# Query/key plane buffering, weight-load timing and fill pacing in the interleaved projection and attention schedule

A Trainium2 kernel in Tile, reviewed for correctness before it was run.

## The reference

~~~python
import numpy as np
import jax
import jax.numpy as jnp
def _softmax(x, axis=-1):
    return jax.nn.softmax(x, axis=axis)
def _gelu(x):
    return jax.nn.gelu(x, approximate=True)
def _silu(x):
    return jax.nn.silu(x)
def _sigmoid(x):
    return jax.nn.sigmoid(x)
def _layernorm(x, axis=-1, eps=1e-05):
    m = jnp.mean(x, axis=axis, keepdims=True)
    v = jnp.var(x, axis=axis, keepdims=True)
    return (x - m) / jnp.sqrt(v + eps)
def _scatter_add(tgt, idx, src, axis=0):
    return tgt.at[idx].add(src)
def _segment_sum(src, seg, n):
    return jax.ops.segment_sum(src, seg, n)
kernel_name = 'mk_gnn_preln_d1_gnn_r8_733625'
def setup_inputs(seed: int=0):
    np.random.seed(seed)
    _w = jnp.asarray
    def _rec_inputs():
        import jax
        import jax.numpy as jnp
        _gk = jax.random.key(seed)
        x = -0.0005963 + 1.001 * jax.random.normal(jax.random.fold_in(_gk, 1), (384, 1024), jnp.float32)
        _s = jax.random.randint(jax.random.fold_in(_gk, 2), (3072,), 0, 384, jnp.int32)
        _d = jax.random.randint(jax.random.fold_in(_gk, 3), (3072,), 0, 384, jnp.int32)
        _loop = jnp.arange(384, dtype=jnp.int32)
        src = jnp.concatenate([_s, _d, _loop])
        dst = jnp.concatenate([_d, _s, _loop])
        _o = jnp.argsort(dst, stable=True)
        src = src[_o]
        dst = dst[_o]
        edge_type_5 = jax.random.randint(jax.random.fold_in(_gk, 12), (6528,), 0, 5, jnp.int32)
        return (x, src, dst, edge_type_5)
    x, src, dst, edge_type_5 = _rec_inputs()
    def _L0_gnn_setup():
        import jax, jax.numpy as jnp
        import numpy as np
        N = 384
        E = 12288
        IN_F = 1024
        OUT_F = 1024
        H = 16
        D = OUT_F // H
        NUM_ETYPES = 4
        def _build_mask(edge_index, edge_type, edge_type_weights, dtype):
            src, dst = (edge_index[0], edge_index[1])
            w = jax.nn.softplus(edge_type_weights)
            mask = jnp.full((N, N), -jnp.inf, dtype=dtype)
            mask = mask.at[src, dst].set(w[edge_type - 1])
            diag = jnp.diagonal(mask)
            idx = jnp.arange(N)
            mask = mask.at[idx, idx].set(jnp.where(jnp.isneginf(diag), w[3], diag))
            return mask
        key = jax.random.key(seed)
        ks = jax.random.split(key, 20)
        p = lambda k, shape: jax.random.normal(k, shape, dtype=jnp.float32) * 0.02
        return {'x': jax.random.normal(ks[0], (N, IN_F), dtype=jnp.float32), 'edge_index': jax.random.randint(ks[1], (2, E), 0, N), 'edge_type': jax.random.randint(ks[2], (E,), 1, NUM_ETYPES + 1), 'edge_type_weights': jnp.ones((NUM_ETYPES,), jnp.float32) + 0.1 * jax.random.normal(ks[3], (NUM_ETYPES,), dtype=jnp.float32), 'wq': p(ks[4], (OUT_F, IN_F)), 'bq': p(ks[5], (OUT_F,)), 'wk': p(ks[6], (OUT_F, IN_F)), 'bk': p(ks[7], (OUT_F,)), 'wv': p(ks[8], (OUT_F, IN_F)), 'bv': p(ks[9], (OUT_F,)), 'wiq': p(ks[10], (OUT_F, OUT_F)), 'biq': p(ks[11], (OUT_F,)), 'wik': p(ks[12], (OUT_F, OUT_F)), 'bik': p(ks[13], (OUT_F,)), 'wiv': p(ks[14], (OUT_F, OUT_F)), 'biv': p(ks[15], (OUT_F,)), 'wo': p(ks[16], (OUT_F, OUT_F)), 'bo': p(ks[17], (OUT_F,))}
    _L0_gnn_all = _L0_gnn_setup()
    _L0_gnn_in = {k: v for k, v in _L0_gnn_all.items() if k in ('edge_type_weights', 'wq', 'bq', 'wk', 'bk', 'wv', 'bv', 'wiq', 'biq', 'wik', 'bik', 'wiv', 'biv', 'wo', 'bo')}
    del _L0_gnn_all
    return {'x': x, 'src': src, 'dst': dst, 'edge_type_5': edge_type_5, 'L0_gnn_edge_type_weights': _L0_gnn_in['edge_type_weights'], 'L0_gnn_wq': _L0_gnn_in['wq'], 'L0_gnn_bq': _L0_gnn_in['bq'], 'L0_gnn_wk': _L0_gnn_in['wk'], 'L0_gnn_bk': _L0_gnn_in['bk'], 'L0_gnn_wv': _L0_gnn_in['wv'], 'L0_gnn_bv': _L0_gnn_in['bv'], 'L0_gnn_wiq': _L0_gnn_in['wiq'], 'L0_gnn_biq': _L0_gnn_in['biq'], 'L0_gnn_wik': _L0_gnn_in['wik'], 'L0_gnn_bik': _L0_gnn_in['bik'], 'L0_gnn_wiv': _L0_gnn_in['wiv'], 'L0_gnn_biv': _L0_gnn_in['biv'], 'L0_gnn_wo': _L0_gnn_in['wo'], 'L0_gnn_bo': _L0_gnn_in['bo']}
def reference(x, src, dst, edge_type_5, L0_gnn_edge_type_weights, L0_gnn_wq, L0_gnn_bq, L0_gnn_wk, L0_gnn_bk, L0_gnn_wv, L0_gnn_bv, L0_gnn_wiq, L0_gnn_biq, L0_gnn_wik, L0_gnn_bik, L0_gnn_wiv, L0_gnn_biv, L0_gnn_wo, L0_gnn_bo):
    import jax
    import jax.numpy as jnp
    def _L0_gnn_ref(x, edge_index, edge_type, edge_type_weights, wq, bq, wk, bk, wv, bv, wiq, biq, wik, bik, wiv, biv, wo, bo):
        import jax, jax.numpy as jnp
        import numpy as np
        N = 384
        E = 12288
        IN_F = 1024
        OUT_F = 1024
        H = 16
        D = OUT_F // H
        NUM_ETYPES = 4
        def _build_mask(edge_index, edge_type, edge_type_weights, dtype):
            src, dst = (edge_index[0], edge_index[1])
            w = jax.nn.softplus(edge_type_weights)
            mask = jnp.full((N, N), -jnp.inf, dtype=dtype)
            mask = mask.at[src, dst].set(w[edge_type - 1])
            diag = jnp.diagonal(mask)
            idx = jnp.arange(N)
            mask = mask.at[idx, idx].set(jnp.where(jnp.isneginf(diag), w[3], diag))
            return mask
        q = x @ wq.T + bq
        k = x @ wk.T + bk
        v = x @ wv.T + bv
        q2 = (q @ wiq.T + biq).reshape(N, H, D).transpose(1, 0, 2)
        k2 = (k @ wik.T + bik).reshape(N, H, D).transpose(1, 0, 2)
        v2 = (v @ wiv.T + biv).reshape(N, H, D).transpose(1, 0, 2)
        mask = _build_mask(edge_index, edge_type, edge_type_weights, x.dtype)
        scale = 1.0 / np.sqrt(D).astype(np.float32)
        scores = jnp.einsum('hnd,hmd->hnm', q2, k2) * scale + mask[None]
        attn = jax.nn.softmax(scores, axis=-1)
        out = jnp.einsum('hnm,hmd->hnd', attn, v2)
        out = out.transpose(1, 0, 2).reshape(N, OUT_F)
        return out @ wo.T + bo
    edge_index = jnp.stack([src, dst])
    h = jnp.maximum(_layernorm(x, axis=-1), 0.0)
    x = x + _L0_gnn_ref(h, edge_index, edge_type_5, L0_gnn_edge_type_weights, L0_gnn_wq, L0_gnn_bq, L0_gnn_wk, L0_gnn_bk, L0_gnn_wv, L0_gnn_bv, L0_gnn_wiq, L0_gnn_biq, L0_gnn_wik, L0_gnn_bik, L0_gnn_wiv, L0_gnn_biv, L0_gnn_wo, L0_gnn_bo)
    return x
_drawn_inputs = setup_inputs
def setup_inputs(seed=0):
    import zlib
    import numpy as np
    out = dict(_drawn_inputs(seed))
    spreads = {}
    factors = {'L0_gnn_edge_type_weights': 61.398,
     'L0_gnn_wq': 8.0,
     'L0_gnn_bq': 8.0,
     'L0_gnn_wk': 8.0,
     'L0_gnn_bk': 64.0,
     'L0_gnn_bv': 7.187,
     'L0_gnn_wiq': 8.0,
     'L0_gnn_biq': 35.58,
     'L0_gnn_wik': 8.0,
     'L0_gnn_bik': 64.0,
     'L0_gnn_biv': 4.526,
     'L0_gnn_bo': 2.887}
    for name, (base, spread) in spreads.items():
        noise = np.random.default_rng([zlib.crc32(name.encode()), seed]).standard_normal(out[name].shape)
        drawn = base * np.exp(spread * noise) if base else spread * noise
        out[name] = jnp.asarray(drawn.astype(out[name].dtype))
    for name, factor in factors.items():
        out[name] = (out[name] * factor).astype(out[name].dtype)
    return out
~~~

## The kernel before

This version deadlocked:

~~~text
DeadlockException: Deadlock detected!
Tile raw_2693 (needed by I-2694, InstDMACopy from kernel.py::62) is waiting for a slot of tag 'raw' (without tag= or offset=, a tile's tag is its name) of pool 'wpool' (bufs=4); all of that tag's slots are held by raw_2403, raw_2460, raw_2549, raw_2636.
Tile iq_2690 (needed by I-2691, InstActivation from kernel.py::660) is waiting for a slot of tag 'qp' of pool 'work' (bufs=2); all of that tag's slots are held by iq_2400, iq_2546.
Tile s_2790 (needed by I-2792, InstMatmult from kernel.py::795) is waiting for a slot of tag 's' (without tag= or offset=, a tile's tag is its name) of pool 'psum' (bufs=4); all of that tag's slots are held by s_2671, s_2736, s_2737, s_2789.
If the tiles on a line above must be live at the same time, raise bufs= for their tag or give some of them another tag.
  line 973, in kernel: with tile.TileContext(nc) as tc:
~~~

Parts that the change does not touch are left out, as marked.

~~~python
from contextlib import ExitStack
import concourse.bass as bass
import concourse.tile as tile
from concourse import mybir
from concourse.masks import make_identity
from concourse._compat import with_exitstack
F32 = mybir.dt.float32
F32R = mybir.dt.float32r
I32 = mybir.dt.int32
F16 = mybir.dt.float16
PSC = 32768.0
HSC = 1024.0
BF16 = mybir.dt.bfloat16
AF = mybir.ActivationFunctionType
OP = mybir.AluOpType
AX = mybir.AxisListType
N, D, NT, KT, NP = 384, 1024, 3, 8, 8
E = 6528
EC = E // 128
CELLS = N * N
EPS = 1e-5
@with_exitstack
def gnn_kernel(ctx: ExitStack, tc: tile.TileContext, x, edges, erows, etw, wq, wk, wv, wiq, wik, wiv, wo,
               bcol, bo, out):
    nc = tc.nc
    const = ctx.enter_context(tc.tile_pool(name="const", bufs=1))
    big = ctx.enter_context(tc.tile_pool(name="big", bufs=1))
    wpool = ctx.enter_context(tc.tile_pool(name="wpool", bufs=4))
    work = ctx.enter_context(tc.tile_pool(name="work", bufs=2))
    psum = ctx.enter_context(tc.tile_pool(name="psum", bufs=2, space=bass.MemoryType.PSUM))
    dram = ctx.enter_context(tc.tile_pool(name="dram", bufs=1, space=bass.MemoryType.DRAM))
    ctx.enter_context(tc.manual_schedule())
    EB = 6
    NTAB, RNG = 3, EC // 3
    JI = [0, 1, 3, 5, 8, 11, 14, RNG]
    WARM, H0 = (24, 2, 0), 4
    DETECTS = (0, 3, 6, 2, 2, 2, 4, 4, 4, 2, 2, 2, 2, 2, 2, 2)
    def bank(tag):
        return psum.tile([128, 512], F32, tag=tag, name=tag, bufs={"g": 3, "s": 4}.get(tag, 1))
    def gtile(tag):
        return big.tile([128, 2, KT, N], F32R, tag=tag, name=tag)
    chunks = [("v", m) for m in range(8)] + [("q", m) for m in range(8)]
    chunks += [("iv", k) for k in range(8)] + [("k", m) for m in range(8)]
    for p in range(8):
        chunks += [("iq", p), ("ik", p)]
    chunks += [("o", k) for k in range(8)]
    W = {"v": wv, "q": wq, "k": wk, "iq": wiq, "ik": wik, "iv": wiv, "o": wo}
    raw, whl = {}, {}
    now = [-1]
    steps = {}
    def soon(n, f):
        if now[0] < 0 or n < 0:
            f()
        else:
            steps.setdefault(now[0] + n, []).append(f)
    NCH = len(chunks)
    def load(w):
# ... lines 58 to 60 left out
        raw[w] = wpool.tile([128, D], F32, tag="raw", name="raw", bufs=4)
        nc.sync.dma_start(raw[w], W[n][m])
    def weight_scale(w):
        return {"iv": u_iv, "iq": u_w, "o": u_o, "k": u_k}.get(chunks[w][0])
    def split_hi(w, dst=None, dve=False, parts=1):
        if w >= NCH:
            return
        if dst is None:
            t = wpool.tile([128, 2, D], F32R, tag="whl", name="whl", bufs=4)
            dst = t.rearrange("p a n -> p (a n)")
        sc = weight_scale(w)
        if sc is not None:
            dst = dst.bitcast(F16)
        whl[w] = dst[:, 0:D], dst[:, D:2 * D]
        hi = whl[w][0]
        if sc is not None:
            if dve:
                nc.vector.tensor_scalar(hi, raw[w], sc, None, op0=OP.mult)
            else:
                for j in range(parts):
                    c = slice(j * D // parts, (j + 1) * D // parts)
                    soon(j if parts > 1 else -1, lambda c=c: nc.scalar.activation(hi[:, c], raw[w][:, c], AF.Copy, scale=sc))
        elif dve:
            nc.vector.tensor_copy(hi, raw[w])
        else:
            for j in range(parts):
                c = slice(j * D // parts, (j + 1) * D // parts)
                soon(j if parts > 1 else -1, lambda c=c: nc.scalar.activation(hi[:, c], raw[w][:, c], AF.Copy))
    def lo_pieces(w, c=0):
        if w < NCH and c < D:
            hi, lo = (a[:, c:c + D // 4] for a in whl[w])
            nc.gpsimd.tensor_tensor(lo, raw[w][:, c:c + D // 4], hi.bitcast(F32), OP.subtract)
            soon(1, lambda: lo_pieces(w, c + D // 4))
    def lo_half(w, c):
        hi, lo = (a[:, c] for a in whl[w])
        nc.vector.scalar_tensor_tensor(lo, raw[w][:, c], weight_scale(w), hi, op0=OP.mult, op1=OP.subtract)
    def split_lo(w, eng=None):
        if w < NCH:
            hi, lo = whl[w]
            sc = weight_scale(w)
            if sc is not None:
                nc.vector.scalar_tensor_tensor(lo, raw[w], sc, hi, op0=OP.mult, op1=OP.subtract)
            else:
                (eng or nc.vector).tensor_tensor(lo, raw[w], hi.bitcast(F32), OP.subtract)
    scan = big.tile([128, 3, D], F32, tag="g4", name="scan")
    SCANS = [("iv", i + 3, i + 5, i) for i in range(8)] + [("k", i + 11, i + 13, i) for i in range(8)]
    SCANS += [("iq", i + 16, i + 18, i) for i in range(8)]
    SCANS += [("ik", i + 23, i + 25 - (i > 3), i) for i in range(8)] + [("o", i + 27, i + 29, i) for i in range(8)]
    SCANS.sort(key=lambda c: c[1])
    SROW = {"iv": 1, "k": 2, "iq": 1, "ik": 2, "o": 1}
    def home(n, at):
        return 2 if at > 24 else 1 if n == "iq" and 16 <= at < 22 else 0
    def scan_buf(i):
        h = home(*SCANS[i][:2])
        return (scan if h == 0 else vF3 if h == 1 else qF3)[:, sum(home(*c[:2]) == h for c in SCANS[:i]) % 3, :]
    def scan_load(w):
        for i, (n, at, _, k) in enumerate(SCANS):
            if at == w:
                nc.sync.dma_start(scan_buf(i), W[n][k])
    def scan_sum(w):
        for i, (n, _, at, k) in enumerate(SCANS):
            if at == w:
                x = scan_buf(i)
                nc.scalar.activation(x, x, AF.Square if n in ("k", "iq", "ik") else AF.Abs,
                                     accum_out=l1[:, SROW[n], k:k + 1])
    def exponent(t):
# ... lines 127 to 141 left out
    def bound_max(w):
        if bound_of(w):
            i, t, _, sq = bound_of(w)
            nc.vector.tensor_reduce(t, l1[:, i, :], axis=AX.X, op=OP.add if sq else OP.max)
    def bound(w):
        _, t, u, sq = bound_of(w)
        ps = bank("g")
        nc.tensor.transpose(ps[:, :128], t.to_broadcast([128, 128]), ident)
        (root_power if sq else power)(t, u, ps[:, :128])
    def bias_max():
        for i, c in enumerate((8, 24, 32)):
# ... lines 153 to 170 left out
    ert = work.tile([128, N], F32, tag="e", name="er", bufs=EB)
# ... lines 172 to 174 left out
    nc.sync.dma_start(er, erows)
    load(0)
    ed = const.tile([128, 3 * EC], I32, name="ed")
    nc.sync.dma_start(ed, edges)
    load(1)
    bc = const.tile([128, 48], F32, name="bc")
    nc.sync.dma_start(bc, bcol)
    ew = const.tile([128, 4], F32, name="ew")
    nc.sync.dma_start(ew, etw.partition_broadcast(128))
    ident = const.tile([128, 128], F32, name="ident")
    make_identity(nc, ident)
    upper = const.tile([128, 128], F32, name="upper")
    small = const.tile([128, 78], F32, name="small")
# ... lines 188 to 195 left out
    l1 = const.tile([128, 3, 8], F32, name="l1")
    nc.vector.memset(epsc, EPS / 4)
    nc.scalar.activation(sq, epsc, AF.Sqrt)
    edge = const.tile([128, 4, EC], F32, name="edge")
# ... lines 200 to 202 left out
    tabs = [dram.tile([CELLS + 128, 1], F32, name=f"tab{g}") for g in range(NTAB)]
    ma = const.tile([128, NT, N], F32, name="ma")
    krow = dram.tile([EC, 128], F32, name="krow")
    zero = work.tile([128, N], F32, tag="e", name="zero", bufs=EB)
    mbt = {}
    def mask_consts():
        nc.gpsimd.memset(upper, 1.0)
        nc.gpsimd.affine_select(upper, upper, pattern=[[1, 128]], compare_op=OP.is_gt, fill=0.0, base=0,
                                channel_multiplier=-1)
        nc.gpsimd.iota(dump.bitcast(I32), pattern=[[0, 1]], base=CELLS, channel_multiplier=1)
        nc.gpsimd.tensor_copy(w8[:, 8:9], dump.bitcast(I32))
        nc.gpsimd.memset(zero, 0.0)
    def mask_fill():
        nc.gpsimd.memset(ma, -3.0e38)
        for j in range(NT):
            nc.gpsimd.tensor_scalar(ma[:, j, j * 128:(j + 1) * 128], ident, 3.0e38, -3.0e38, op0=OP.mult, op1=OP.add)
    def table_clear(g):
        nc.sync.dma_start(tabs[g][:CELLS, :].rearrange("(j p m) o -> p j (m o)", p=128, m=N),
                          zero[:, None, :].to_broadcast([128, NT, N]))
    def mask_floats():
        nc.gpsimd.tensor_copy(ed.bitcast(F32), ed)
    def mask_keys():
        nc.gpsimd.tensor_scalar(tmpe[:, 0, :], tmpe[:, 0, :], float(N), None, op0=OP.mult)
        nc.gpsimd.tensor_tensor(key, tmpe[:, 0, :], tmpe[:, 1, :], OP.add)
    def softplus_a():
        nc.vector.tensor_scalar(w8[:, 0:4], ew, 0.0, None, op0=OP.max)
        nc.vector.scalar_tensor_tensor(w8[:, 4:8], ew, -1.0, ew, op0=OP.mult, op1=OP.min)
    def softplus_b():
        nc.scalar.activation(w8[:, 4:8], w8[:, 4:8], AF.Exp)
        nc.scalar.activation(w8[:, 4:8], w8[:, 4:8], AF.Ln, bias=1.0)
        nc.scalar.activation(sq, epsc, AF.Exp)
    def softplus_c():
        nc.vector.tensor_tensor(w8[:, 4:8], w8[:, 4:8], w8[:, 0:4], OP.add)
        nc.vector.tensor_scalar(w8[:, 4:8], w8[:, 4:8], 8.0, 1.0e-37, op0=OP.mult, op1=OP.max)
    def mask_values():
        t, ty = tmpe[:, 0, :], tmpe[:, 2, :]
        nc.gpsimd.tensor_scalar(val, ty, 0.0, w8[:, 7:8], op0=OP.is_equal, op1=OP.mult)
        for i in range(4):
            nc.gpsimd.tensor_scalar(t, ty, float(i + 1), w8[:, 4 + i:5 + i], op0=OP.is_equal, op1=OP.mult)
            nc.gpsimd.tensor_tensor(val, val, t, OP.add)
    krt = work.tile([128, N], F32, tag="e", name="kr", bufs=EB)
    kf = ert[:, :2 * EC]
    def key_rows():
        nc.gpsimd.tensor_copy(kf, er)
        nc.gpsimd.tensor_scalar(kf[:, :EC], kf[:, :EC], float(N), None, op0=OP.mult)
        nc.gpsimd.tensor_tensor(krt[:, :EC], kf[:, :EC], kf[:, EC:], OP.add)
        nc.sync.dma_start(krow.rearrange("c j -> (c j)").rearrange("(p e) -> p e", p=128), krt[:, :EC])
    rows = {}
    PA = 6
    sc_order = [r * RNG + j for j in range(RNG) for r in range(NTAB)]
    def parts(g):
        return [(r * RNG + g * PA, min(r * RNG + (g + 1) * PA, (r + 1) * RNG)) for r in range(NTAB)]
    krv = {}
    def key_load(g, s):
        if s == 0:
            t = work.tile([128, 2, NT, N], F32, tag="pt", name="rows")
            krv[g] = t.rearrange("p a k n -> p (a k n)")
        c0, c1 = parts(g)[s]
        dst = krv[g][:, s * PA * 128:(s * PA + c1 - c0) * 128]
        for c in range(c0, c1):
            rows[c] = krv[g][:, (s * PA + c - c0) * 128:(s * PA + c - c0 + 1) * 128]
        nc.sync.dma_start(dst, krow[c0:c1, :].rearrange("c j -> (c j)").partition_broadcast(128))
    def mask_base():
        for j in range(NT):
            d = work.tile([128, N], F32, tag="e", name="d", bufs=EB)
            nc.gpsimd.tensor_tensor(d[:, :128], ident, w8[:, 7:8].to_broadcast([128, 128]), OP.mult)
            blk = ma[:, j, j * 128:(j + 1) * 128]
            nc.gpsimd.tensor_tensor(blk, blk, d[:, :128], OP.add)
    def mask_detect(c):
        junk = work.tile([128, 128], mybir.dt.bfloat16, tag="junk", name="junk", bufs=2)
        nc.vector.scalar_tensor_tensor(junk, rows[c], key[:, c:c + 1], upper,
                                       op0=OP.is_equal, op1=OP.mult, accum_out=cnt[:, c:c + 1])
    def mask_index(j0, j1):
        k, n, i, t0 = (a.rearrange("p (r j) -> p r j", r=NTAB)[:, :, j0:j1] for a in (key, cnt, idx, tmpe[:, 0, :]))
        nc.vector.scalar_tensor_tensor(t0, n, 2.0 * CELLS, k, op0=OP.mult, op1=OP.add)
        nc.vector.tensor_scalar(i, t0, w8[:, 8:9], None, op0=OP.min)
    def mask_scatter(i):
        c = sc_order[i]
        nc.gpsimd.indirect_dma_start(out=tabs[c // RNG],
                                     out_offset=bass.IndirectOffsetOnAxis(ap=idx[:, c:c + 1], axis=0),
                                     in_=val[:, c:c + 1], in_offset=None)
    def mask_load(g):
        assert nsc[0] == EC
        if g % 2 == 0:
            mbt["t"] = work.tile([128, 2, NT, N], F32, tag="pt", name="mbs")
        mbt[g] = mbt["t"][:, g % 2, :, :]
        nc.gpsimd.dma_start(mbt[g], tabs[g][:CELLS, :].rearrange("(j p m) o -> p j (m o)", p=128, m=N))
    def mask_select(g):
        nc.vector.copy_predicated(ma, mbt[g].bitcast(I32), mbt[g])
    hT = gtile("g1")
    lnt = work.tile([128, N], F32, tag="e", name="lnt", bufs=EB)
    var, negm, root, vq, inv, rstd = (lnt[:, c:c + NT] for c in (4, 8, 12, 16, 20, 24))
    var = lnt[:, 1:2 * NT:2]
    rrow = work.tile([128, N], F32, tag="qp", name="rrow")
    def ln_bn(t, h):
        nc.vector.bn_stats(lnt[:, 30 + 12 * t + 6 * h:36 + 12 * t + 6 * h], xt[t][:, h * 512:(h + 1) * 512])
    def ln_mean(t):
        nc.vector.bn_aggr(lnt[:, 2 * t:2 * t + 2],
                          lnt[:, 30 + 12 * t:42 + 12 * t].rearrange("p (a b) -> p a b", a=2))
        if t < 2:
            nc.scalar.mul(negm[:, t:t + 1], lnt[:, 2 * t:2 * t + 1], -1.0)
    def ln_root():
        nc.scalar.activation(root, var, AF.Sqrt, bias=epsc, scale=0.25)
        nc.scalar.activation(vq, var, AF.Identity, bias=epsc, scale=0.25)
    def ln_rstd():
        nc.vector.reciprocal(inv, root)
        nc.vector.tensor_tensor(inv, inv, vq, OP.mult)
        nc.vector.tensor_tensor(root, root, inv, OP.add)
        nc.vector.reciprocal(rstd, root)
    def ln_row():
        ps = bank("s")
        for t in range(NT):
            nc.tensor.transpose(ps[:, t * 128:(t + 1) * 128], rstd[:, t:t + 1].to_broadcast([128, 128]), ident)
        nc.scalar.activation(rrow, ps[:, :N], AF.Copy)
    def ln_sub(t, c0, c1, eng):
        src, dst = xt[t][:, c0:c1], xn[t][:, c0:c1]
        if eng is nc.scalar:
            nc.scalar.activation(dst, src, AF.Identity, bias=negm[:, t:t + 1])
        elif eng is nc.gpsimd:
            nc.gpsimd.tensor_tensor(dst, src, lnt[:, 2 * t:2 * t + 1].to_broadcast([128, c1 - c0]), OP.subtract)
        else:
            nc.vector.tensor_scalar(dst, src, lnt[:, 2 * t:2 * t + 1], None, op0=OP.subtract)
    def ln_transpose(t):
        pss = []
        for half in range(2):
            ps = bank("s" if t < 2 else "ga"[half])
            for j in range(4):
                k = half * 4 + j
                nc.tensor.transpose(ps[:, j * 128:(j + 1) * 128], xn[t][:, k * 128:(k + 1) * 128], ident)
            pss.append(ps)
        return pss
    def ln_hi(t, half, ps, eng=None):
        hi = hT[:, 0, half * 4:half * 4 + 4, t * 128:(t + 1) * 128]
        if eng is None:
            nc.scalar.activation(hi, ps.rearrange("p (k n) -> p k n", k=4), AF.Relu)
        else:
            eng.tensor_scalar(hi, ps.rearrange("p (k n) -> p k n", k=4), 0.0, None, op0=OP.max)
    def ln_lo(t, half, ps):
        hi = hT[:, 0, half * 4:half * 4 + 4, t * 128:(t + 1) * 128]
        lo = hT[:, 1, half * 4:half * 4 + 4, t * 128:(t + 1) * 128]
        nc.vector.scalar_tensor_tensor(lo, ps.rearrange("p (k n) -> p k n", k=4), 0.0, hi.bitcast(F32),
                                       op0=OP.max, op1=OP.subtract)
    def warm(n):
        for i in range(n):
            ps = bank("g")
            nc.tensor.transpose(ps[:, :128], ident, ident)
    mask_consts()
    warm(WARM[0])
    ln_bn(0, 0)
    ln_bn(0, 1)
    ln_mean(0)
    ln_sub(0, 0, 512, nc.scalar)
    ln_sub(0, 512, D, nc.gpsimd)
    p0 = ln_transpose(0)
    warm(WARM[1])
    ln_bn(1, 0)
    ln_bn(1, 1)
    ln_mean(1)
    ln_sub(1, 0, 512, nc.scalar)
    ln_sub(1, 512, D, nc.gpsimd)
    ln_hi(0, 0, p0[0])
    ln_hi(0, 1, p0[1])
    key_rows()
    load(2)
    load(3)
    for s in range(NTAB):
        key_load(0, s)
    ln_bn(2, 0)
    ln_bn(2, 1)
    ln_mean(2)
    ln_sub(2, 0, 512, nc.vector)
    ln_sub(2, 512, D, nc.vector)
    p1 = ln_transpose(1)
    warm(WARM[2])
    ln_hi(1, 0, p1[0])
    ln_hi(1, 1, p1[1])
    p2 = ln_transpose(2)
    t0 = wpool.tile([128, 2, D], F32R, tag="whl", name="whl", bufs=4)
    whl[0] = (t0[:, 0, :], t0[:, 1, :])
    nc.vector.tensor_copy(t0[:, 0, 0:512], raw[0][:, 0:512])
    nc.scalar.activation(t0[:, 0, 512:D], raw[0][:, 512:D], AF.Copy)
    for c in (slice(0, 512), slice(512, D)):
        nc.gpsimd.tensor_tensor(t0[:, 1, c], raw[0][:, c], t0[:, 0, c].bitcast(F32), OP.subtract)
    load(4)
    ln_hi(2, 0, p2[0], nc.vector)
    ln_hi(2, 1, p2[1])
# ... lines 389 to 406 left out
    def colmm(ps, w, src, k):
        hi, lo = whl[w]
        a, b = src[k] if isinstance(src, list) else (src[:, 0, k, :], src[:, 1, k, :])
        mm3(ps[:, :N], hi[:, k * 128:(k + 1) * 128], lo[:, k * 128:(k + 1) * 128], a, b, k == 0, k == KT - 1)
    def evac(ps, hi, lo, bias):
        nc.scalar.activation(hi, ps[:, :N], AF.Identity, bias=bias)
        if lo is not None:
            after(lambda: nc.vector.scalar_tensor_tensor(lo, ps[:, :N], bias, hi.bitcast(F32), op0=OP.add,
                                                         op1=OP.subtract))
    def after(f):
        if now[0] < 0:
            f()
        else:
            later.append(f)
    def evac_k(ps, hi, lo, bias):
        f = work.tile([128, N], F32, tag="e", name="f", bufs=EB)
        nc.scalar.activation(f, ps[:, :N], AF.Identity, bias=bias, scale=s_k)
        nc.scalar.activation(hi, f, AF.Copy)
        post.append(lambda: nc.vector.tensor_tensor(lo, f, hi.bitcast(F32), OP.subtract))
    def evac_f(ps, dst, m, bias):
        f = work.tile([128, N], F32, tag="e", name="f", bufs=EB)
        nc.vector.tensor_tensor(f, ps[:, :N], rrow, OP.mult)
        nc.scalar.activation(dst[:, m, :], f, AF.Identity, bias=bias)
        nc.scalar.activation(f, dst[:, m, :], AF.Square if dst is qF else AF.Abs, accum_out=l1[:, 0, m:m + 1])
    def planes_of(k, dst, src, u):
        if 0 <= k < KT:
            nc.scalar.activation(dst[:, 0, k, :], src[:, k, :], AF.Copy, scale=u)
            post.append(lambda: nc.vector.scalar_tensor_tensor(dst[:, 1, k, :], src[:, k, :], u, dst[:, 0, k, :],
                                                               op0=OP.mult, op1=OP.subtract))
    w = 0
# ... lines 437 to 442 left out
    def slot_head(w):
# ... lines 444 to 455 left out
        h_planes(w)
        load(w + 5)
        scan_load(w)
    def bounds(w):
# ... lines 460 to 478 left out
    def proj(src, dst, bidx, extra=None):
        nonlocal w
        for m in range(8):
            slot_head(w)
            ps = bank("g")
            if w == 0:
                al = (0, N)
                for a, b, ks, (n0, n1) in ((0, 0, range(KT), (0, 256)), (0, 0, range(KT), (256, N)),
                                           (1, 0, range(4), al), (0, 1, range(4), al), (1, 0, range(4, KT), al),
                                           (0, 1, range(4, KT), al)):
                    for k in ks:
                        nc.tensor.matmul(ps[:, n0:n1], whl[0][a][:, k * 128:(k + 1) * 128], src[:, b, k, n0:n1],
                                         start=(a == b == k == n0 == 0), stop=(b == 1 and k == KT - 1))
            else:
                for k in range(KT):
                    colmm(ps, w, src, k)
# ... lines 495 to 501 left out
            if bidx != 1:
                pend.append(lambda ps=ps, m=m: evac_f(ps, dst, m, bc[:, bidx * 8 + m:bidx * 8 + m + 1]))
            else:
                pend.append(lambda ps=ps, m=m: evac_k(ps, dst[:, 0, m, :], dst[:, 1, m, :],
                                                      bc[:, bidx * 8 + m:bidx * 8 + m + 1]))
            if extra:
                extra(m)
            w += 1
    hk = [work.tile([128, 2, N], F16, tag="pl", name="hk", bufs=8) for _ in range(KT)]
    hs = {}
    def h_planes(w):
        k, s = divmod(w - H0, 2)
        if s == 0 and 0 <= k < KT:
            hs[k] = work.tile([128, N], F32, tag="e", name="hs", bufs=EB)
            nc.vector.tensor_tensor(hs[k], hT[:, 0, k, :].bitcast(F32), hT[:, 1, k, :].bitcast(F32), OP.add)
        if s == 1 and 0 <= k < KT:
            nc.vector.scalar_tensor_tensor(hs[k], hs[k], HSC, rrow, op0=OP.mult, op1=OP.mult)
        if s == 0 and 0 <= k - 1 < KT:
            f = hs.pop(k - 1)
# ... lines 521 to 538 left out
    res = big.tile([128, NT, D], F32, tag="g5", name="res")
    xb = [res[:, t, :] for t in range(NT)]
    bob = {}
    def residual(k):
        if k == 0:
            for j in range(2):
                bob[j] = work.tile([128, 512], F32, tag="aof", name="bot", bufs=3)
# ... lines 546 to 565 left out
            if nsc[0] < EC:
                mask_scatter(nsc[0])
                nsc[0] += 1
    def staged(tag):
        g = gtile(tag).rearrange("p a k n -> p (a k n)")
        f = g.bitcast(F32)[:, 0:KT * N]
        return f, f.rearrange("p (k n) -> p k n", k=KT), \
            g.bitcast(F16)[:, 2 * KT * N:].rearrange("p (a k n) -> p a k n", a=2, k=KT)
    f, vF, vT = staged("g2")
    vF3 = f.rearrange("p (c n) -> p c n", c=3)
    proj(hT, vF, 2, extra_v)
    f, qF, qT = staged("g3")
    qF3 = f.rearrange("p (c n) -> p c n", c=3)
    proj(hT, qF, 0, extra_q)
    accs = [bank("ssssag"[i]) for i in range(6)]
    for k in range(8):
        slot_head(w)
        hi, lo = whl[w]
        for t in range(NT):
            for h in range(2):
                mm3(accs[t * 2 + h], vT[:, 0, k, t * 128:(t + 1) * 128], vT[:, 1, k, t * 128:(t + 1) * 128],
                    hi[:, h * 512:(h + 1) * 512], lo[:, h * 512:(h + 1) * 512], k == 0, k == KT - 1)
        bounds(w)
        detects(2)
        scatters(2)
        if k == 0:
            mask_base()
        w += 1
    vhl = None
    def v2_early():
        tv = work.tile([128, 512], F32, tag="aof", name="tv", bufs=3)
        nc.scalar.activation(tv, accs[5], AF.Copy)
        accs[5] = tv
    def v2_max(i):
        nc.vector.tensor_reduce(vmax[:, i:i + 1], accs[i], axis=AX.X, op=OP.max, apply_absolute_value=True)
    def v2_top():
        nc.vector.tensor_tensor(u_sum, u_v, u_iv, OP.mult)
        nc.vector.tensor_tensor(t_sum, t_v, t_iv, OP.mult)
        nc.vector.tensor_scalar(bias_ao, bc[:, 40:48], u_sum, None, op0=OP.mult)
        nc.vector.tensor_reduce(vmax[:, 6:7], bias_ao, axis=AX.X, op=OP.max, apply_absolute_value=True)
        nc.vector.tensor_reduce(t_v2, vmax[:, 0:7], axis=AX.X, op=OP.max)
    def v2_scale():
        ps = bank("g")
        nc.tensor.transpose(ps[:, :128], t_v2.to_broadcast([128, 128]), ident)
        power(t_v2, u_v2, ps[:, :128])
        nc.vector.tensor_scalar(bias_ao, bias_ao, u_v2, 0.5, op0=OP.mult, op1=OP.mult)
        nc.vector.scalar_tensor_tensor(t_out, t_v2, 2.0, t_sum, op0=OP.mult, op1=OP.mult)
    def mask_scale():
        for j in range(NT):
            nc.vector.tensor_scalar(ma[:, j, :], ma[:, j, :], u_c, -3.0e38, op0=OP.mult, op1=OP.max)
    def o_scale():
        _, t, u, _ = bound_of(W0 + 6)
        ps = bank("g")
        nc.tensor.transpose(ps[:, :128], t.to_broadcast([128, 128]), ident)
        def rest():
            power(t, u, ps[:, :128])
            nc.vector.tensor_tensor(t_out, t_out, t_o, OP.mult)
        later.append(rest)
    def v2_evac(i):
        t, h = divmod(i, 2)
        hi, lo = (vhl[:, t, h * 8:h * 8 + 8, s, :] for s in range(2))
        a = accs[i].rearrange("p (a b) -> p a b", a=8)
        nc.scalar.activation(hi, a, AF.Copy, scale=u_v2)
        post.append(lambda: nc.vector.scalar_tensor_tensor(lo, a, u_v2, hi, op0=OP.mult, op1=OP.subtract))
    def extra_k(m):
        nonlocal vhl
        if m == 2:
            vhl = big.tile([128, NT, 2 * NP, 2, 64], F16, tag="g4", name="vhl")
        if m == 0:
            pend.extend((lambda i=i: v2_max(i)) for i in (3, 4))
            pend.append(v2_top)
        if m >= 2:
            pend.append(lambda: v2_evac((5, 0, 1, 2, 3, 4)[m - 2]))
        scatters(2)
        if m >= 5:
            mask_load(m - 5)
        if m >= 2:
            residual_add(m - 2)
    v2_early()
    for i in (5, 0, 1, 2):
        v2_max(i)
    kT = gtile("g2")
    proj([(t[:, 0, :], t[:, 1, :]) for t in hk], kT, 1, extra_k)
    flush(True)
    ao = gtile("g1").bitcast(F16).rearrange("p a k n -> p (a k n)")[:, :2 * KT * N]
    ao = ao.rearrange("p (a k n) -> p a k n", a=2, k=KT)
    qk = {}
    gps = {}
    def qk_done(w):
        n, p = chunks[w]
        pl = qk[n, p] = work.tile([128, 2, N], F16, tag="qp" if n == "iq" else "kp", name=n)
        hi, lo = pl[:, 0, :], pl[:, 1, :]
        ps, b = gps[w][:, :N], (bias_q if n == "iq" else bias_k)[:, p:p + 1]
        if n == "iq":
            nc.scalar.activation(hi, ps, AF.Identity, bias=b)
            after(lambda: nc.vector.scalar_tensor_tensor(lo, ps, b, hi, op0=OP.add, op1=OP.subtract))
        else:
            f = work.tile([128, 512], F32, tag="aof", name="f", bufs=3)[:, :N]
            nc.scalar.activation(f, ps, AF.Identity, bias=b, scale=u_k2)
            after(lambda: nc.vector.tensor_copy(hi, f))
            after(lambda: nc.gpsimd.tensor_tensor(lo, f, hi, OP.subtract))
    tasks, later = [], []
    def run_later():
        todo = later[:]
        later.clear()
        for f in todo:
            f()
    def run_tasks():
        while tasks:
            tasks.pop(0)()
    def qk_head(w):
        if pendq:
            pendq.pop(0)()
        if 0 < w - W0 < NTAB:
            mask_select(w - W0)
        split_hi(w + 2, None, False, 2 if w + 2 < WO else 1)
        eng = nc.gpsimd if (w + 2) % 2 == PAR else None
        if w + 2 >= WO:
            later.append(lambda: later.append(lambda: split_lo(w + 2)))
        elif eng is None and now[0] >= 0:
            for j in range(2):
                soon(j + 2, lambda c=j * 512: lo_half(w + 2, slice(c, c + 512)))
        elif now[0] >= 0:
            soon(0, lambda: lo_pieces(w + 2))
        else:
            split_lo(w + 2, eng)
        load(w + 5)
        scan_load(w)
        scan_sum(w)
        if w == W0:
            mask_select(0)
        if w == W0 + NTAB - 1:
            mask_scale()
        bound_max(w)
        if w == W0 + 7:
            o_scale()
    def fill_qk():
        nonlocal w
        for p in range(8):
            for n in ("iq", "ik"):
                tasks.append(lambda w=w: qk_head(w))
                if now[0] < 0:
                    run_tasks()
                gps[w] = bank("g")
                src = qT if n == "iq" else kT
                for k in range(KT):
                    colmm(gps[w], w, src, k)
                    if k == 5 and w == W0 + 1:
                        bounds(w)
                    yield 3
                pendq.append(lambda w=w: qk_done(w))
                w += 1
        tasks.append(lambda: pendq.pop(0)())
    pendq = []
    W0 = 32
    WO = NCH - 8
    DT = (0,)
    PRE, STEP, UNIT, SMM, AMM = 84, 2.04, 0.168, 0.7, 1.69
    WSTEPS = (35, 37, 41, 44, 47, 51)
    PAR, ODVE = 1, ()
    otile = {}
    oacc = {}
    KH = 4
    def wo_prep(k):
        dst = None
        if k == 4:
            otile[0] = gtile("g3").rearrange("p a k n -> p (a k n)")
        if 4 <= k < 7:
            g, b = otile[0], (k - 4) * 2048
            dst = g[:, b:b + 2048]
        split_hi(WO + k, dst, k in ODVE)
        later.append(lambda: later.append(lambda: split_lo(WO + k)))
        load(WO + k + 3)
    def omm(t, h, k, c=(0, 512)):
        hi, lo = (a[:, h * 512 + c[0]:h * 512 + c[1]] for a in whl[WO + k])
        mm3(oacc[t, h][:, c[0]:c[1]], ao[:, 0, k, t * 128:(t + 1) * 128], ao[:, 1, k, t * 128:(t + 1) * 128],
            hi, lo, k in (0, KH), k in (KH - 1, KT - 1))
    OT = [(0, 0), (0, 1), (1, 0), (1, 1), (2, 0), (2, 1)]
    OREADY = 18
    wready = [0, 0] + [99] * 6
    def ysum(a, c=(0, 512)):
        t, h = OT[a]
        y = xb[t][:, h * 512 + c[0]:h * 512 + c[1]]
        nc.vector.scalar_tensor_tensor(y, oacc[t, h][:, c[0]:c[1]], t_out, y, op0=OP.mult, op1=OP.add)
        return y
    ysums = []
    def flush_y(n=6):
        for _ in range(min(n, len(ysums))):
            ysum(ysums.pop(0))
    def fill_o():
        first = [(a, k) for c in (0, 2) for a in range(3) for k in (c, c + 1)]
        first += [(a, k) for a in range(3, 6) for k in range(KH)]
        for a, k in first:
            while now[0] < wready[k] or now[0] < 6 * k + OREADY:
                yield 0
            if k == 0:
                oacc[OT[a]] = bank("g")
            omm(*OT[a], k)
            if k == KH - 1:
                ysums.append(a)
            yield 4
        bank_step = (0, 0, 0, 49, 50)
        todo = [(a, k) for k in range(KH, 7) for a in (0, 1, 3, 4, 2)]
        while todo:
            ready = [q for q in todo if now[0] >= max(6 * q[1] + OREADY, wready[q[1]], bank_step[q[0]])]
            if not ready:
                yield 0
                continue
            a, k = ready[0]
            todo.remove(ready[0])
            if k == KH:
                oacc[OT[a]] = bank("gggss"[a])
            omm(*OT[a], k)
            yield 4
    def in_dma(i):
        return i < S - 2
    def tile_of(i):
        p, r = divmod(i, 6)
        return p, r // 2, r % 2
    st_ps, es, sts, tps, avs, aof = {}, {}, {}, {}, {}, {}
    S = 48
    TERMS = ((0, 0), (1, 0), (0, 1))
    def do_S(i):
        p, t, _ = tile_of(i)
        q, k = qk["iq", p], qk["ik", p]
        pair = [bank("s") for _ in range(2)]
        for j, (a, b) in enumerate(TERMS):
            for o in range(2):
                r = slice(o * 64, o * 64 + 64)
                nc.tensor.matmul(pair[o][:, :N], q[r, a, t * 128:(t + 1) * 128], k[r, b, :], start=(j == 0), stop=(j == 2))
        st_ps[i], st_ps[i + 1] = pair
    def do_ttr(i):
        t = tile_of(i)[1]
        e = es[i] = work.tile([128, N], F32, tag="e", name="e", bufs=EB)
        if i % 2 == 0:
            sts[i // 2] = work.tile([128, 6], F32, tag="s", name="s", bufs=5)
        s = sts[i // 2]
        nc.vector.tensor_tensor_reduce(e, st_ps.pop(i)[:, :N], ma[:, t, :], neg_c, 3.0e38, OP.add, OP.min,
                                       s[:, i % 2:i % 2 + 1])
    def do_exp(i):
        s, o = sts[i // 2], i % 2
        nc.scalar.activation(es[i], es[i], AF.Exp, bias=s[:, o:o + 1], scale=-1.0, accum_out=s[:, 2 + o:3 + o])
    ptv, plv = [], []
    def pt_setup():
        for _ in range(2):
            f = work.tile([128, 2, NT, N], F32, tag="pt", name="pt").rearrange("p a k n -> p (a k n)").bitcast(F16)
            ptv.extend(f[:, j * 6 * N:(j + 1) * 6 * N].rearrange("p (c n) -> p c n", c=6) for j in range(2))
    def factor(i):
        return sts[i // 2][:, 4 + i % 2:5 + i % 2]
    def do_recip(i):
# ... lines 816 to 826 left out
    def do_high(i):
        planes[i] = work.tile([128, 2, N], F16, tag="pl", name="pl", bufs=8)
        nc.scalar.activation(planes[i][:, 0, :], es[i], AF.Copy, scale=factor(i))
    def do_low(i):
        pl = planes[i]
        nc.vector.scalar_tensor_tensor(pl[:, 1, :], es.pop(i), factor(i), pl[:, 0, :], op0=OP.mult, op1=OP.subtract)
    def do_turn(i):
        pt, c = pt_of(i)
# ... lines 835 to 839 left out
    def do_pt(i):
# ... lines 841 to 843 left out
        nc.scalar.activation(hi, pv, AF.Copy, scale=PSC)
        later.append(lambda: nc.vector.scalar_tensor_tensor(lo, pv, PSC, hi, op0=OP.mult, op1=OP.subtract))
    def av_mm(p):
        ps = avs[p] = bank("a")
# ... lines 848 to 853 left out
    def do_ao(p):
        f = aof[p] = work.tile([128, 512], F32, tag="aof", name="aof", bufs=3)[:, :N]
# ... lines 856 to 873 left out
    LAGH, LAGL, LAGT = (5, 5), (6, 6), (6, 6)
    fill(PRE)
    pt_setup()
    wp = 2
    t_at = {i + 5: i for i in range(S) if not in_dma(i)}
    a_at = {6 * p + 13 if p < 7 else 54: p for p in range(8)}
    for i in range(S + 12):
        now[0] = i
        scores = i < S and i % 2 == 0
        r = (STEP - SMM * scores - AMM * (i in a_at) - 0.33 * (i in t_at)) / UNIT
        fill(r / 2)
        if scores:
# ... lines 886 to 937 left out
    for c in ((0, 256), (256, 512)):
        oacc[OT[5]] = bank("g" if c[0] else "a")
        for k in range(KH, 8):
            omm(*OT[5], k, c)
        finish(5, c)
def kernel(x, src, dst, edge_type_5, L0_gnn_edge_type_weights, L0_gnn_wq, L0_gnn_bq, L0_gnn_wk, L0_gnn_bk,
# ... lines 944 to 968 left out
    for name, a in ins.items():
        arrays[f"in_{name}_dram"] = a
        args.append(nc.dram_tensor(f"in_{name}_dram", a.shape, mybir.dt.from_np(a.dtype), kind="ExternalInput").ap())
    args.append(nc.dram_tensor("out_0_dram", (N, D), F32, kind="ExternalOutput").ap())
# ... lines 973 to 977 left out
~~~

## The change

The change gives the per-head-pair query and key planes three slots each, so that projections can run a full pair further ahead of the score matmuls. It issues each weight-row load one step after the chunk head, when the slot it replaces is closer to being free, so the sync queue is held less. It also lowers the per-step matmul budget slightly, so that fill work follows the attention steps more closely.

~~~diff
--- before.py
+++ after.py
@@ -292,9 +292,9 @@
     hT = gtile("g1")
     lnt = work.tile([128, N], F32, tag="e", name="lnt", bufs=EB)
     var, negm, root, vq, inv, rstd = (lnt[:, c:c + NT] for c in (4, 8, 12, 16, 20, 24))
     var = lnt[:, 1:2 * NT:2]
-    rrow = work.tile([128, N], F32, tag="qp", name="rrow")
+    rrow = work.tile([128, N], F32, tag="qp", name="rrow", bufs=3)
     def ln_bn(t, h):
         nc.vector.bn_stats(lnt[:, 30 + 12 * t + 6 * h:36 + 12 * t + 6 * h], xt[t][:, h * 512:(h + 1) * 512])
     def ln_mean(t):
         nc.vector.bn_aggr(lnt[:, 2 * t:2 * t + 2],
@@ -652,9 +652,9 @@
     qk = {}
     gps = {}
     def qk_done(w):
         n, p = chunks[w]
-        pl = qk[n, p] = work.tile([128, 2, N], F16, tag="qp" if n == "iq" else "kp", name=n)
+        pl = qk[n, p] = work.tile([128, 2, N], F16, tag="qp" if n == "iq" else "kp", name=n, bufs=3)
         hi, lo = pl[:, 0, :], pl[:, 1, :]
         ps, b = gps[w][:, :N], (bias_q if n == "iq" else bias_k)[:, p:p + 1]
         if n == "iq":
             nc.scalar.activation(hi, ps, AF.Identity, bias=b)
@@ -688,9 +688,9 @@
         elif now[0] >= 0:
             soon(0, lambda: lo_pieces(w + 2))
         else:
             split_lo(w + 2, eng)
-        load(w + 5)
+        soon(LD, lambda: load(w + 5))
         scan_load(w)
         scan_sum(w)
         if w == W0:
             mask_select(0)
@@ -719,10 +719,11 @@
     pendq = []
     W0 = 32
     WO = NCH - 8
     DT = (0,)
-    PRE, STEP, UNIT, SMM, AMM = 84, 2.04, 0.168, 0.7, 1.69
+    PRE, STEP, UNIT, SMM, AMM = 84, 2.0, 0.168, 0.7, 1.69
     WSTEPS = (35, 37, 41, 44, 47, 51)
+    LD = 1
     PAR, ODVE = 1, ()
     otile = {}
     oacc = {}
     KH = 4
~~~

## The check

The check is the build for the chip, then a run in the instruction-level simulator with its race detector on. The run must end, and the outputs must be finite and agree with the reference within bounds. The ways it can end:

A. it passes
B. a data race: two accesses to the same memory (SBUF, PSUM or DRAM) that nothing orders, a PSUM bank conflict among them
C. a semaphore race: a wait that different increments can meet, or an increment or clear that is not ordered with a wait and can change what the wait sees
D. deadlock or hang: instructions wait on each other for ever, whether the build finds the cycle, the simulator stops, or the run times out
E. NaN or inf turns up in an output or on the way
F. wrong values: finite, but they differ from the reference by more than the check allows
G. a read of memory that was never written or still holds another tile's data, or an access out of bounds
H. the build refuses the kernel: no space, an operand or instruction that the hardware rules do not allow, or a check of the builder such as low-precision accumulation
I. the chip stops the program with an error

## The review, before the run

The schedule is manual, so each engine follows code order. A slot cycle needs a tile's first write to precede, in code order, the last reader of the tile it evicts, with a path back through the blocked engine.

**Cause of the old failure.** Chunk c begins at unit 24c and `fill(PRE)` covers 84. At STEP 2.04, `iq` of pair 4 is evacuated at unit 216, which falls in the first half of step 14. With two slots it needed pair 2's slot, which is read until `do_S(16)`. ScalarE stopped there. The exps and high planes behind it stopped too, the score banks filled, and PE stopped at `s_2790`. This matches the reported ids. The `raw` line can follow from blocked `split_hi` work.

**qp with three slots.** At STEP 2.0 an even step gives 7.74 units, an odd step 11.9, and an AV step is 10.06 lower. `iq` of pair p+3 lands at unit 48p+168.
- This gives step 8 for pair 3, 14 for pair 4, 20 for pair 5, 26 for pair 6 and 32 for pair 7.
- The evicted pairs have their last `do_S` at steps 4, 10, 16, 22 and 28, so every eviction follows its last reader by about four steps.
- `rrow` shares the tag with the same `bufs=3`. Its visible readers, `evac_f` and `h_planes`, are finished before the qk phase.

**kp.** `ik` lands 24 units after its `iq`, so it has more room. Each `ik` is ready in time: pair 2 at step 6 against 12, pair 7 at step 34 against 42.

**raw.** Heads fall at steps 1, 3, 6, 8, 11, 14, 17, 20, 23, 26, 28 and 32.
- `load(w + 5)` evicts chunk w+1, whose low plane ends three steps after head w-1. A gap of two puts both in the same step.
- For `lo_half` the reader was appended to `steps` first, so order is kept.
- At step 29 the load may precede the last `lo_pieces` call. Sync then waits for a GpSimd subtract whose high plane was written at steps 26–27. Nothing visible makes that subtract depend on later sync work, so there is no cycle.

**Load deadline.** `split_hi(w + 2)` reads `raw` about seven steps after the delayed load. `wo_prep(4)` reads row 52 at step 41; its load is issued at step 33. The lambda captures the parameter `w`, and `LD` is bound before `fill(PRE)`. With `now[0] < 0` the load stays immediate.

**whl.** There are four slots, and head c evicts chunk c-2, whose matmuls are already issued. Low planes are emitted at most three steps after a head, while the chunk that reads them starts five or more later.

**PSUM.** `g` 3, `s` 4 and `a` 1 make eight banks. `qk_done` of a chunk precedes the allocation that reuses its `g` bank. The `o_scale` bank at step 8 takes chunk 5's slot, already free.

**Output fill.** It needs 156 units. Steps 34 to 59 give about 230, and the last gated rows (k=6, from step 54) still have about 60. The `flush_y` calls are not shown, so the `g` handover from outputs 0–2 to 3–5 cannot be closed line by line.

**SBUF.** Visible tiles come to about: const 7.7 KB, big 98.3 KB, wpool 49.2 KB and work 56.0 KB. That is 211.2 KB including the added 3072 bytes. The Trainium skill's SBUF page puts usable space near 208 KiB, or 213.0 KB, leaving about 1.8 KB. A hidden tile of 2 KB would break it.

**Numerics and reads.** No operand, scale, dtype or accumulation flag changes. Tile orders slot reuse, and each load still precedes the `split_hi` that reads its row, so neither a race nor an unwritten read appears.

The least trusted place is the `g` bank handover in `fill_o` under the new pacing, then the SBUF margin.

A 0.73, B 0.02, C 0.01, D 0.14, E 0.01, F 0.02, G 0.01, H 0.05, I 0.01

Forecast: A

## The result

The version passed the check.

## Why

**Query planes (`qp`).** Instruction numbers grow in code order. In the old build I-2691, the ScalarE write of `iq_2690`, stands before I-2792, the matmul into `s_2790`. Its slots were held by `iq_2400` and `iq_2546`.

The holder's last reader is a `do_S` matmul on PE. By the visible budget (`PRE` 84, 24 units per chunk), the old STEP put `iq` of pair 3 in step 8, pair 4 in step 14 and pair 5 in step 19. With two slots they evict pairs 1, 2 and 3, whose last `do_S` is at steps 10, 16 and 22. In each case the waiter precedes the reader that would free it.

ScalarE then waits for PE. PE waits for a bank of `s`, which only DVE work frees, and that work comes to depend on I-2691 or on ScalarE results behind it. The message has no line for tag `e`, so DVE's stop is not shown as a slot wait. One printed candidate is the low plane of the same tile, which `qk_done` queues through `after` and which reads I-2691's result on DVE. The calls of `run_later` are omitted, so the exact link stays open.

With `bufs=3`, pair p+3 evicts pair p. Its evacuation falls in steps 8, 14, 20, 26 and 32, and the last `do_S` of the evicted pair is at 4, 10, 16, 22 and 28. Every reader now stands about four steps before the waiter. `iq` of pair 2 takes the slot of `rrow`, whose visible readers `evac_f` and `h_planes` are finished.

**The slip nearby.** STEP 2.0 alone would not reverse the order by this count: with two slots, pair 3 at step 8 would still precede `do_S(10)`. Not run.

**Weight rows (`raw`).** `iq` is evacuated in the head of the following `ik` chunk w, so I-2694 is plausibly that head's load. It evicts row w+1, an even chunk, whose low plane is made by `lo_half` on DVE at `soon(j + 2, ...)` after head w-1.

When heads are two steps apart, the old immediate load came before the second half. With `soon(LD, lambda: load(w + 5))` both land in the same step, and the reader was appended first. By the same count the old heads before the evacuation of pair 6, at steps 22 and 24, are two steps apart. For GpSimd rows `lo_pieces` may still trail the load. The pass shows that no such wait closes a cycle.

The delay leaves about seven steps before `split_hi(w + 2)` reads the row. The lambda captures the parameter `w` of `qk_head`, not the changing outer counter.

**PSUM.** Tags `g` 3, `s` 4 and `a` 1 fill the eight banks and are unchanged. Each `qk_done` precedes the reuse of its `g` bank. The handover from outputs 0–2 to 3–5 depends on `flush_y` calls in omitted lines; the pass closes it.

**Space.** The third slots add 1536 bytes to each of `qp` and `kp` per partition. The build accepted them; the exact margin is not shown.

**Not settled.** The three edits were run only together. Nothing shows whether the third `kp` slot, the delayed load or the new STEP was needed. `do_turn` is omitted: if it issues on the sync queue, a blocked load would hold it back, and the delay would matter more.

## On a chip

The pass checks ordering and values, but STEP and UNIT only place instructions in code order, so nothing shown tells how the engines keep pace on a chip. In chunk 0 of `proj` two column ranges share a bank and only the first matmul has `start`; the Trainium skill's PSUM page supports this, since that flag clears the written-bits of the whole bank on the quadrants written. A chip run is not shown.

## The review in hindsight

The forecast was right. The deciding step was counting fill units to a step for each `iq` evacuation and comparing it with the last `do_S` of the evicted pair: 8, 14, 20, 26, 32 against 4, 10, 16, 22, 28. The raw-load order through `steps` was also worked out correctly as far as the visible lines allow.

One claim went too far: naming pair 4 at step 14 as the place where ScalarE stopped, with "This matches the reported ids" as support. The ids do not show that pair. Consecutive ids make `s_2736`/`s_2737` and `s_2789`/`s_2790` two `do_S` pairs, and the waiting `iq` lies between `s_2671` and the first of them. At the old pacing pair 6 gives that pattern: it is evacuated in step 24 and evicts pair 4, whose last `do_S` is at step 28; for pair 4 the `do_S` that frees its slot is already the `s_2736`/`s_2737` one.

The review also did not note that no `e` line appears in the message. That leaves the DVE part of the chain open, and the printed `after` line in `qk_done` is a candidate it did not name.

## What to carry to other kernels

When a pool tag is shared by a producer that runs ahead, compare two places in code order for every trip: where the new tile is first written, and where the tile it evicts is last read. If the write comes first, check whether the blocked engine also feeds that reader, directly or through other engines. When a load is moved later, check both ends: the last reader of the evicted slot and the first use of the loaded data. The deadlock message here lists slot waits, so an engine stopped on a data dependency may have no line there.
